# Splitting the last FFN hidden tiles by batch, and redistributing attention normalisation, output scaling and stores over ScalarE, GpSimd and VectorE

A Trainium2 kernel in raw Bass, reviewed for correctness before it was run.

## The reference

~~~python
import numpy as np
import jax
import jax.numpy as jnp
def _softmax(x, axis=-1):
    return jax.nn.softmax(x, axis=axis)
def _gelu(x):
    return jax.nn.gelu(x, approximate=True)
def _silu(x):
    return jax.nn.silu(x)
def _sigmoid(x):
    return jax.nn.sigmoid(x)
def _layernorm(x, axis=-1, eps=1e-05):
    m = jnp.mean(x, axis=axis, keepdims=True)
    v = jnp.var(x, axis=axis, keepdims=True)
    return (x - m) / jnp.sqrt(v + eps)
def _scatter_add(tgt, idx, src, axis=0):
    return tgt.at[idx].add(src)
def _segment_sum(src, seg, n):
    return jax.ops.segment_sum(src, seg, n)
kernel_name = 'mk_flamingo_gated_d1_seqx_r8_7c5b67'
def setup_inputs(seed: int=0):
    np.random.seed(seed)
    _w = jnp.asarray
    def _rec_inputs():
        import jax
        import jax.numpy as jnp
        _rk = jax.random.key(seed)
        x = 7.22e-05 + 1 * jax.random.normal(jax.random.fold_in(_rk, 1), (4, 256, 256), jnp.float32)
        _lenS = 256 - jax.random.randint(jax.random.fold_in(_rk, 7), (4,), 0, max(1, 256 // 4) + 1, jnp.int32)
        _lenS2 = 256 - jax.random.randint(jax.random.fold_in(_rk, 8), (4,), 0, max(1, 256 // 4) + 1, jnp.int32)
        _ctx_1024P = jax.random.normal(jax.random.fold_in(_rk, 11), (4, 16, 128), jnp.float32)
        _ctx_1024c = jax.random.dirichlet(jax.random.fold_in(_rk, 511), 0.3 * jnp.ones((16,), jnp.float32), (4, 256))
        _ctx_1024t = jnp.einsum('bsk,bkd->bsd', _ctx_1024c, _ctx_1024P)
        _ctx_1024t = _ctx_1024t * jax.lax.rsqrt(jnp.mean(jnp.square(_ctx_1024t)) + 1e-12) * 0.953939
        ctx_1024 = 2.81802e-05 + 1.00001 * (_ctx_1024t + 0.3 * jax.random.normal(jax.random.fold_in(_rk, 611), (4, 256, 128), jnp.float32))
        _g = jax.random.normal(jax.random.fold_in(_rk, 9001), (2, 1), jnp.float32)
        _g = jnp.sign(_g) * jnp.maximum(jnp.abs(_g), 1.0) + (_g == 0) * 1.0
        g_xattn = _g[0]
        g_ffn = _g[1]
        return (x, ctx_1024, g_xattn, g_ffn)
    x, ctx_1024, g_xattn, g_ffn = _rec_inputs()
    def _L0_xattn_setup():
        import jax, jax.numpy as jnp
        import numpy as np
        key = jax.random.key(seed)
        ks = jax.random.split(key, 6)
        B, L, N, C, D = (8, 64, 256, 128, 128)
        return {'teacher_logits': jax.random.normal(ks[0], (B, L, N), dtype=jnp.float32), 'teacher_features': jax.random.normal(ks[1], (B, N, C), dtype=jnp.float32), 'Wq': jax.random.normal(ks[2], (D, C), dtype=jnp.float32) * (1.0 / np.sqrt(C)), 'bq': jnp.zeros((D,), dtype=jnp.float32), 'Wk': jax.random.normal(ks[3], (D, C), dtype=jnp.float32) * (1.0 / np.sqrt(C)), 'bk': jnp.zeros((D,), dtype=jnp.float32)}
    _L0_xattn_all = _L0_xattn_setup()
    _L0_xattn_in = {k: v for k, v in _L0_xattn_all.items() if k in ('Wq', 'bq', 'Wk', 'bk')}
    del _L0_xattn_all
    def _L0_ffn_setup():
        import jax, jax.numpy as jnp
        import numpy as np
        BF16 = jnp.bfloat16
        E4M3 = jnp.float8_e4m3fn
        FEATURES = 256
        HIDDEN = 1024
        B, S = (4, 256)
        def _qdot(x, w, out_dtype=BF16):
            return jnp.dot(x.astype(E4M3), w.astype(E4M3), preferred_element_type=out_dtype)
        key = jax.random.key(seed)
        k1, k2, k3 = jax.random.split(key, 3)
        x = jax.random.normal(k1, (B, S, FEATURES), dtype=BF16)
        w_gating = jax.random.normal(k2, (2, FEATURES, HIDDEN), dtype=jnp.float32) / np.sqrt(FEATURES)
        w_linear = jax.random.normal(k3, (HIDDEN, FEATURES), dtype=jnp.float32) / np.sqrt(HIDDEN)
        return {'x': x, 'w_gating': w_gating, 'w_linear': w_linear}
    _L0_ffn_all = _L0_ffn_setup()
    _L0_ffn_in = {k: v for k, v in _L0_ffn_all.items() if k in ('w_gating', 'w_linear')}
    del _L0_ffn_all
    return {'x': x, 'ctx_1024': ctx_1024, 'g_xattn': g_xattn, 'g_ffn': g_ffn, 'L0_xattn_Wq': _L0_xattn_in['Wq'], 'L0_xattn_bq': _L0_xattn_in['bq'], 'L0_xattn_Wk': _L0_xattn_in['Wk'], 'L0_xattn_bk': _L0_xattn_in['bk'], 'L0_ffn_w_gating': _L0_ffn_in['w_gating'], 'L0_ffn_w_linear': _L0_ffn_in['w_linear']}
def reference(x, ctx_1024, g_xattn, g_ffn, L0_xattn_Wq, L0_xattn_bq, L0_xattn_Wk, L0_xattn_bk, L0_ffn_w_gating, L0_ffn_w_linear):
    import jax
    import jax.numpy as jnp
    def _L0_xattn_ref(teacher_logits, teacher_features, Wq, bq, Wk, bk):
        import jax, jax.numpy as jnp
        import numpy as np
        query = jnp.einsum('bnc,dc->bnd', teacher_features, Wq) + bq
        key = jnp.einsum('bnc,dc->bnd', teacher_features, Wk) + bk
        energy = jnp.einsum('bnd,bmd->bnm', query, key)
        attention = jax.nn.softmax(energy, axis=-1)
        x_m = jnp.einsum('bln,bmn->blm', teacher_logits, attention)
        return x_m
    def _L0_ffn_ref(x, w_gating, w_linear):
        import jax, jax.numpy as jnp
        import numpy as np
        BF16 = jnp.bfloat16
        E4M3 = jnp.float8_e4m3fn
        FEATURES = 256
        HIDDEN = 1024
        B, S = (4, 256)
        def _qdot(x, w, out_dtype=BF16):
            return jnp.dot(x.astype(E4M3), w.astype(E4M3), preferred_element_type=out_dtype)
        ff_gate = _qdot(x, w_gating[0])
        gate_value = jax.nn.gelu(ff_gate)
        ff1 = _qdot(x, w_gating[1])
        activations = gate_value * ff1
        outputs = _qdot(activations, w_linear)
        return outputs
    x = x + jnp.tanh(g_xattn[0]) * _L0_xattn_ref(_layernorm(x, axis=-1), ctx_1024, L0_xattn_Wq, L0_xattn_bq, L0_xattn_Wk, L0_xattn_bk)
    x = x + jnp.tanh(g_ffn[0]) * _L0_ffn_ref(_layernorm(x, axis=-1), L0_ffn_w_gating, L0_ffn_w_linear)
    return x
_drawn_inputs = setup_inputs
def setup_inputs(seed=0):
    import zlib
    import numpy as np
    out = dict(_drawn_inputs(seed))
    spreads = {'L0_xattn_bq': (0.0, 0.1), 'L0_xattn_bk': (0.0, 0.1)}
    factors = {}
    for name, (base, spread) in spreads.items():
        noise = np.random.default_rng([zlib.crc32(name.encode()), seed]).standard_normal(out[name].shape)
        drawn = base * np.exp(spread * noise) if base else spread * noise
        out[name] = jnp.asarray(drawn.astype(out[name].dtype))
    for name, factor in factors.items():
        out[name] = (out[name] * factor).astype(out[name].dtype)
    return out
~~~

## The kernel before

This version passed the check below.

~~~python
from contextlib import ExitStack
import concourse.bass as bass
from concourse import mybir
F32 = mybir.dt.float32
F16 = mybir.dt.float16
BF16 = mybir.dt.bfloat16
FP8 = mybir.dt.float8e4
U16 = mybir.dt.uint16
I32 = mybir.dt.int32
ALU = mybir.AluOpType
ACT = mybir.ActivationFunctionType
AX_X = mybir.AxisListType.X
P = 128
ACT_SCALE = 2.0 ** -8
ROUND_TO_E4M3 = 1.5 * 2.0 ** 30
WL_SLOPE = 2.0 ** 20 - 4
WL_OFFSET = 2.0 ** 14
def flamingo_block(nc, params_ctxT, x, xT, w_gating, w_linear, out):
    B, _, LT, D = x.shape
    KC, L = xT.shape[2], xT.shape[3]
    C = params_ctxT.shape[0]
    NPAR = 2 * C + 4
    NWG, _, _, _, WCOLS = w_gating.shape
    HT = w_linear.shape[1]
    assert L == LT * P and D == KC * P and C == P and 2 * L == 512
    JC = WCOLS // P
    GB = 2
    G = B // GB
    TOK = GB * L
    TT = TOK // P
    NAQ = 5
    LAG = 3
    EPS = 1e-5
    WLC = 1
    WARM_UP = 6
    CTX_CUTS = ((0, 1), (1, 2), (2, 4))
    X_AFTER = (3, 5)
    ctx = ExitStack()
    with ctx:
        def sb(name, shape, dt):
            return ctx.enter_context(nc.sbuf_tensor(name, shape, dt))
        def sem(name):
            return ctx.enter_context(nc.semaphore(name))
        par = sb("par", [P, NPAR + B * L], F32)
        wqT, wkT = par[:, 0:P], par[:, P:2 * P]
        bq, bk = par[:, 2 * P:2 * P + 1], par[:, 2 * P + 1:2 * P + 2]
        gates = par[:, 2 * P + 2:2 * P + 4]
        cT = par[:, NPAR:]
        x_sb = sb("x_sb", [P, B, LT, D], F32)
        xT_sb = sb("xT_sb", [P, B, KC, L], F32)
        wg8 = sb("wg8", [P, NWG, KC, 2, WCOLS], FP8)
        wl32 = sb("wl32", [P, HT, D], F32)
        wl_exp = sb("wl_exp", [P, HT, D], F32)
        wl_big = sb("wl_big", [P, HT, D], F32)
        wl_sum = sb("wl_sum", [P, HT, D], F32)
        wl_q = sb("wl_q", [P, HT, D], BF16)
        idle = sb("idle", [P, TOK], BF16)
        table = sb("table", [P, 1], F32)
        ident = sb("ident", [P, P], F32)
        neg_half = sb("neg_half", [P, B, LT], F32)
        tg = sb("tg", [P, 2], F32)
        ntg = sb("ntg", [P, 1], F32)
        yscale = sb("yscale", [P, 1], F32)
        qT = sb("qT", [P, B * L], F32)
        kT = sb("kT", [P, B * L], F32)
        nmax = sb("nmax", [P, B, LT], F32)
        esum = sb("esum", [P, B, LT], F32)
        rsum = sb("rsum", [P, B, LT], F32)
        e = sb("e", [P, B, LT, L], F32)
        attn = sb("attn", [P, B, LT, L], F32)
        attnT = sb("attnT", [P, B, KC, D], F32)
        st1 = sb("st1", [P, B, LT, 6], F32)
        mv1 = sb("mv1", [P, B, LT, 2], F32)
        ve1 = sb("ve1", [P, B, LT], F32)
        r1 = sb("r1", [P, B, LT], F32)
        s1 = sb("s1", [P, B, LT], F32)
        nr1 = sb("nr1", [P, B, LT], F32)
        nms1 = sb("nms1", [P, B, LT], F32)
        xs = sb("xs", [P, B, LT, D], F32)
        x2 = sb("x2", [P, B, LT, D], F32)
        st2 = sb("st2", [P, B, LT, 6], F32)
        mv2 = sb("mv2", [P, B, LT, 2], F32)
        ve2 = sb("ve2", [P, B, LT], F32)
        r2 = sb("r2", [P, B, LT], F32)
        nm2 = sb("nm2", [P, B, LT], F32)
        nmr2 = sb("nmr2", [P, B, LT], F32)
        xh = sb("xh", [P, B, LT, D], F32)
        xq = sb("xq", [P, B // GB, KC, TOK], FP8)
        gl = sb("gl", [P, 2, TOK], BF16)
        ap = sb("ap", [P, 2, TOK], F16)
        aq = sb("aq", [P, NAQ, TOK], F16)
        yo = sb("yo", [P, B, LT, D], F32)
        bank = [ctx.enter_context(nc.psum_tensor(f"bank{i}", [P, 512], F32)) for i in range(8)]
        def halves(t):
            return t[:, :].rearrange("p (a c) -> p a c", a=2)
        q_b = [bank[0], bank[1]]
        k_b = [bank[7], bank[5]]
        enrg = bank[2:6]
        turn_b = [bank[6], bank[1]]
        pv_b = [bank[7], bank[0]]
        gate_b = bank[2:4]
        up_b = bank[4:6]
        y_b = [bank[0:2], bank[6:8]]
        x2_b = [bank[6], bank[1], bank[6], bank[7]]
        s_ctx = [sem(f"s_ctx{c}") for c in range(len(CTX_CUTS))]
        s_x = [sem(f"s_x{b}") for b in range(B)]
        s_xT = [sem(f"s_xT{b}") for b in range(B)]
        s_wg = [sem(f"s_wg{c}") for c in range(NWG)]
        s_wl = [sem(f"s_wl{h}") for h in range(2)]
        ident_zero = sem("ident_zero")
        ident_ready = sem("ident_ready")
        consts_ready = sem("consts_ready")
        gates_ready = sem("gates_ready")
        yscale_ready = sem("yscale_ready")
        idle_ready = sem("idle_ready")
        ntg_ready = sem("ntg_ready")
        q_done = sem("q_done")
        k_done = sem("k_done")
        q_ready = sem("q_ready")
        k_ready = sem("k_ready")
        energy_done = sem("energy_done")
        max_ready = sem("max_ready")
        exp_ready = sem("exp_ready")
        rsum_ready = sem("rsum_ready")
        attn_ready = sem("attn_ready")
        attn_turned = sem("attn_turned")
        attnT_ready = sem("attnT_ready")
        pv_done = sem("pv_done")
        st1_ready = sem("st1_ready")
        mv1_ready = sem("mv1_ready")
        ve1_ready = sem("ve1_ready")
        r1_ready = sem("r1_ready")
        nr1_ready = sem("nr1_ready")
        s1_ready = sem("s1_ready")
        nms1_ready = sem("nms1_ready")
        xs_ready = sem("xs_ready")
        act_xs_ready = sem("act_xs_ready")
        x2_ready = sem("x2_ready")
        st2_ready = sem("st2_ready")
        mv2_ready = sem("mv2_ready")
        ve2_ready = sem("ve2_ready")
        wl_exp_ready = sem("wl_exp_ready")
        wl_big_ready = sem("wl_big_ready")
        wl_sum_ready = sem("wl_sum_ready")
        wl_q_ready = sem("wl_q_ready")
        r2_ready = sem("r2_ready")
        nm2_ready = sem("nm2_ready")
        nmr2_ready = sem("nmr2_ready")
        xh_ready = sem("xh_ready")
        act_xh_ready = sem("act_xh_ready")
        xh_turned = sem("xh_turned")
        xq_ready = sem("xq_ready")
        gate_done = sem("gate_done")
        up_done = sem("up_done")
        gelu_ready = sem("gelu_ready")
        prod_ready = sem("prod_ready")
        aq_ready = sem("aq_ready")
        ffn2_done = sem("ffn2_done")
        y_ready = sem("y_ready")
        s_out = sem("s_out")
        block = ctx.enter_context(nc.Block())
        @block.sync
        def _(sp):
            for c, (b0, b1) in enumerate(CTX_CUTS):
                cols = slice(NPAR + b0 * L if b0 else 0, NPAR + b1 * L)
                sp.dma_start(par[:, cols], params_ctxT[:, cols]).then_inc(s_ctx[c], 16)
            for b in range(B):
                sp.dma_start(x_sb[:, b], x[b]).then_inc(s_x[b], 16)
            def load_w_linear(h):
                half = slice(h * HT // 2, (h + 1) * HT // 2)
                sp.dma_start(wl32[:, half], w_linear[:, half]).then_inc(s_wl[h], 16)
            load_w_linear(0)
            for b in range(B):
                sp.dma_start(xT_sb[:, b], xT[b]).then_inc(s_xT[b], 16)
            load_w_linear(1)
            for k in range(B * LT):
                b, t = divmod(k, LT)
                sp.wait_ge(y_ready, k + 1)
                sp.dma_start(out[b, :, t], yo[:, b, t]).then_inc(s_out, 16)
            sp.wait_ge(s_out, 16 * B * LT)
        @block.gpsimd
        def _(pool):
            nc.gpsimd.memset(neg_half[:, :, :], -0.5).then_inc(consts_ready, 1)
            nc.gpsimd.memset(ident[:, :], 0.0).then_inc(ident_zero, 1)
            pool.wait_ge(ident_zero, 1)
            nc.gpsimd.affine_select(out=ident[:, :], in_=ident[:, :], compare_op=ALU.not_equal, fill=1.0,
                                    base=0, pattern=[[-1, P]], channel_multiplier=1).then_inc(ident_ready, 1)
            def load_w_gating(c):
                pool.dma_start(wg8[:, c], w_gating[c]).then_inc(s_wg[c], 16)
            def shift_x(b):
                pool.wait_ge(nms1_ready, 1)
                for t in range(LT):
                    nc.gpsimd.tensor_scalar(xs[:, b, t], x_sb[:, b, t], 1.0, nms1[:, b, t:t + 1], ALU.mult,
                                            ALU.add).then_inc(xs_ready, 1)
            def scales1():
                pool.wait_ge(mv1_ready, LT * B)
                nc.gpsimd.tensor_scalar(ve1[:, :, :], mv1[:, :, :, 1], EPS, None, ALU.add).then_inc(ve1_ready, 1)
                pool.wait_ge(ve1_ready, 1)
                nc.gpsimd.tensor_tensor(r1[:, :, :], ve1[:, :, :], neg_half[:, :, :], ALU.pow).then_inc(r1_ready, 1)
                pool.wait_ge(r1_ready, 1)
                pool.wait_ge(ntg_ready, 1)
                nc.gpsimd.tensor_scalar(nr1[:, :, :], r1[:, :, :], ntg[:, 0:1], None, ALU.mult).then_inc(nr1_ready, 1)
                nc.gpsimd.tensor_scalar(s1[:, :, :], r1[:, :, :], tg[:, 0:1], None, ALU.mult).then_inc(s1_ready, 1)
                pool.wait_ge(nr1_ready, 1)
                nc.gpsimd.tensor_tensor(nms1[:, :, :], nr1[:, :, :], mv1[:, :, :, 0], ALU.mult).then_inc(nms1_ready, 1)
            def rstd2(b):
                pool.wait_ge(ve2_ready, b + 1)
                nc.gpsimd.tensor_tensor(r2[:, b], ve2[:, b], neg_half[:, 0], ALU.pow).then_inc(r2_ready, 1)
                if b >= 2:
                    pool.wait_ge(r2_ready, b + 1)
                    pool.wait_ge(nm2_ready, b - 1)
                    nc.gpsimd.tensor_tensor(nmr2[:, b], nm2[:, b], r2[:, b], ALU.mult).then_inc(nmr2_ready, 1)
            def round_wl(c):
                q = slice(c * WLC, (c + 1) * WLC)
                flat = lambda t: t[:, q].rearrange("p j d -> p (j d)")
                pool.wait_ge(wl_exp_ready, 2 * c * WLC // HT + 1)
                nc.gpsimd.tensor_scalar(flat(wl_big), flat(wl_exp), WL_SLOPE, WL_OFFSET, ALU.mult,
                                        ALU.add).then_inc(wl_big_ready, 1)
                pool.wait_ge(wl_big_ready, c + 1)
                nc.gpsimd.tensor_tensor(flat(wl_sum), flat(wl_big), flat(wl32), ALU.add).then_inc(wl_sum_ready, 1)
                pool.wait_ge(wl_sum_ready, c + 1)
                nc.gpsimd.tensor_tensor(flat(wl_q), flat(wl_sum), flat(wl_big), ALU.subtract).then_inc(wl_q_ready, 1)
            pool.wait_ge(s_ctx[1], 16)
            for c in range(NWG):
                load_w_gating(c)
            pool.wait_ge(consts_ready, 1)
            scales1()
            shift_x(0)
            shift_x(1)
            round_wl(0)
            rstd2(0)
            rstd2(1)
            round_wl(1)
            rstd2(2)
            round_wl(2)
            rstd2(3)
            for c in range(3, HT // WLC):
                round_wl(c)
        @block.scalar
        def _(act):
            act.wait_ge(s_ctx[0], 16)
            nc.scalar.activation(tg[:, :], gates, ACT.Tanh).then_inc(gates_ready, 1)
            def q_out(b):
                act.wait_ge(q_done, b + 1)
                nc.scalar.activation(qT[:, b * L:(b + 1) * L], q_b[b % 2][:, 0:L], ACT.Identity,
                                     bias=bq).then_inc(q_ready, 1)
            def k_out(b):
                act.wait_ge(k_done, b + 1)
                nc.scalar.activation(kT[:, b * L:(b + 1) * L], k_b[b % 2][:, 0:L], ACT.Identity,
                                     bias=bk).then_inc(k_ready, 1)
            def exps(b):
                act.wait_ge(max_ready, b + 1)
                for t in range(LT):
                    nc.scalar.activation(e[:, b, t], halves(enrg[b])[:, t], ACT.Exp,
                                         bias=nmax[:, b, t:t + 1],
                                         accum_out=esum[:, b, t:t + 1]).then_inc(exp_ready, 1)
            def attn_out(b):
                act.wait_ge(attn_turned, b + 1)
                nc.scalar.copy(attnT[:, b].rearrange("p k d -> p (k d)"), turn_b[b % 2][:, :]).then_inc(attnT_ready, 1)
            def shift_x(b):
                act.wait_ge(nms1_ready, 1)
                for t in range(LT):
                    nc.scalar.activation(xs[:, b, t], x_sb[:, b, t], ACT.Identity,
                                         bias=nms1[:, b, t:t + 1]).then_inc(act_xs_ready, 1)
            def norm2(b):
                act.wait_ge(nmr2_ready, b - 1)
                for t in range(LT):
                    nc.scalar.activation(xh[:, b, t], x2[:, b, t], ACT.Identity, bias=nmr2[:, b, t:t + 1],
                                         scale=r2[:, b, t:t + 1]).then_inc(act_xh_ready, 1)
            def xq_out(b):
                act.wait_ge(xh_turned, b + 1)
                g, o = b // GB, (b % GB) * L
                nc.scalar.activation(xq[:, g, :, o:o + L], halves(x2_b[b]), ACT.Copy,
                                     saturate=False).then_inc(xq_ready, 1)
            def gelu(n):
                act.wait_ge(gate_done, n + 1)
                if n >= 2:
                    act.wait_ge(prod_ready, n - 1)
                nc.scalar.activation(gl[:, n % 2], gate_b[n % 2][:, :], ACT.Gelu_apprx_tanh).then_inc(gelu_ready, 1)
            q_out(0)
            k_out(0)
            q_out(1)
            k_out(1)
            q_out(2)
            k_out(2)
            exps(0)
            q_out(3)
            k_out(3)
            exps(1)
            attn_out(0)
            exps(2)
            attn_out(1)
            exps(3)
            nc.scalar.activation(table[:, :], tg[:, 0:1], ACT.Gelu_apprx_tanh)
            attn_out(2)
            shift_x(2)
            attn_out(3)
            shift_x(3)
            xq_out(0)
            xq_out(1)
            for n in range(G * HT):
                gelu(n)
                if n == X_AFTER[0] - 2:
                    norm2(2)
                if n == X_AFTER[1] - 2:
                    norm2(3)
                if n == X_AFTER[0]:
                    xq_out(2)
                if n == X_AFTER[1]:
                    xq_out(3)
        @block.vector
        def _(dve):
            def stats1(b):
                dve.wait_ge(s_x[b], 16)
                for t in range(LT):
                    nc.vector.bn_stats(st1[:, b, t], x_sb[:, b, t]).then_inc(st1_ready, 1)
                for t in range(LT):
                    dve.wait_ge(st1_ready, LT * b + t + 1)
                    nc.vector.bn_aggr(mv1[:, b, t], st1[:, b, t]).then_inc(mv1_ready, 1)
            def row_max(b):
                dve.wait_ge(energy_done, b + 1)
                nc.vector.tensor_reduce(nmax[:, b], halves(enrg[b]), AX_X, ALU.max,
                                        negate=True).then_inc(max_ready, 1)
            def normalise(b):
                dve.wait_ge(exp_ready, LT * (b + 1))
                nc.vector.reciprocal(rsum[:, b], esum[:, b]).then_inc(rsum_ready, 1)
                dve.wait_ge(rsum_ready, b + 1)
                for t in range(LT):
                    nc.vector.tensor_scalar(attn[:, b, t], e[:, b, t], rsum[:, b, t:t + 1], None,
                                            ALU.mult).then_inc(attn_ready, 1)
            def add_attention(b):
                dve.wait_ge(pv_done, b + 1)
                dve.wait_ge(s1_ready, 1)
                if b < 2:
                    dve.wait_ge(xs_ready, LT * (b + 1))
                else:
                    dve.wait_ge(act_xs_ready, LT * (b - 1))
                for t in range(LT):
                    nc.vector.scalar_tensor_tensor(x2[:, b, t], halves(pv_b[b % 2])[:, t], s1[:, b, t:t + 1], xs[:, b, t],
                                                   ALU.mult, ALU.add).then_inc(x2_ready, 1)
            def stats2(b):
                for t in range(LT):
                    dve.wait_ge(x2_ready, LT * b + t + 1)
                    nc.vector.bn_stats(st2[:, b, t], x2[:, b, t]).then_inc(st2_ready, 1)
                for t in range(LT):
                    dve.wait_ge(st2_ready, LT * b + t + 1)
                    nc.vector.bn_aggr(mv2[:, b, t], st2[:, b, t]).then_inc(mv2_ready, 1)
                dve.wait_ge(mv2_ready, LT * (b + 1))
                nc.vector.tensor_scalar(ve2[:, b], mv2[:, b, :, 1], EPS, None, ALU.add).then_inc(ve2_ready, 1)
                if b >= 2:
                    nc.vector.tensor_scalar(nm2[:, b], mv2[:, b, :, 0], -1.0, None, ALU.mult).then_inc(nm2_ready, 1)
            def norm2(b):
                dve.wait_ge(r2_ready, b + 1)
                for t in range(LT):
                    nc.vector.tensor_scalar(xh[:, b, t], x2[:, b, t], mv2[:, b, t, 0:1], r2[:, b, t:t + 1],
                                            ALU.subtract, ALU.mult).then_inc(xh_ready, 1)
            def wl_exponents(h):
                dve.wait_ge(s_wl[h], 16)
                half = slice(h * HT // 2, (h + 1) * HT // 2)
                nc.vector.tensor_scalar(wl_exp[:, half].bitcast(I32), wl32[:, half].bitcast(I32), 0x7F800000, None,
                                        ALU.bitwise_and).then_inc(wl_exp_ready, 1)
            whole = slice(0, TOK)
            def batch(i):
                return slice(i * L, (i + 1) * L)
            def product(n, toks):
                dve.wait_ge(up_done, n + 1)
                dve.wait_ge(gelu_ready, n + 1)
                if n >= 2:
                    dve.wait_ge(aq_ready, n - 1)
                nc.vector.scalar_tensor_tensor(ap[:, n % 2, toks], up_b[n % 2][:, toks], ACT_SCALE,
                                               gl[:, n % 2, toks], ALU.mult, ALU.mult).then_inc(prod_ready, 1)
            def round_product(n, toks):
                dve.wait_ge(prod_ready, n + 1 + (toks.start > 0))
                if n >= NAQ:
                    dve.wait_ge(ffn2_done, n - NAQ + 1)
                nc.vector.tensor_scalar(aq[:, n % NAQ, toks].bitcast(U16), ap[:, n % 2, toks].bitcast(U16),
                                        ROUND_TO_E4M3, ROUND_TO_E4M3, ALU.add, ALU.subtract).then_inc(aq_ready, 1)
            def finish(g, i, t):
                b = GB * g + i
                dve.wait_ge(ffn2_done, HT * (g + 1) + g * i)
                nc.vector.scalar_tensor_tensor(yo[:, b, t], halves(y_b[g][i])[:, t], yscale[:, 0:1], x2[:, b, t],
                                               ALU.mult, ALU.add).then_inc(y_ready, 1)
            nc.vector.memset(idle[:, :], 0.0).then_inc(idle_ready, 1)
            dve.wait_ge(gates_ready, 1)
            nc.vector.tensor_scalar(ntg[:, :], tg[:, 0:1], -1.0, None, ALU.mult).then_inc(ntg_ready, 1)
            nc.vector.tensor_scalar(yscale[:, :], tg[:, 1:2], 1.0 / ACT_SCALE, None, ALU.mult).then_inc(yscale_ready, 1)
            for b in range(B - 1):
                stats1(b)
            row_max(0)
            stats1(B - 1)
            row_max(1)
            normalise(0)
            wl_exponents(0)
            row_max(2)
            normalise(1)
            row_max(3)
            normalise(2)
            wl_exponents(1)
            normalise(3)
            for b in range(2):
                add_attention(b)
                stats2(b)
            norm2(0)
            norm2(1)
            add_attention(2)
            stats2(2)
            add_attention(3)
            dve.wait_ge(yscale_ready, 1)
            for n in range(G * HT - 1):
                product(n, whole)
                round_product(n, whole)
                if n == 0:
                    stats2(3)
                if n == HT + LAG:
                    finish(0, 0, 0)
                if n == HT + LAG + 1:
                    finish(0, 0, 1)
                    finish(0, 1, 0)
                if n == HT + LAG + 2:
                    finish(0, 1, 1)
            for i in range(GB):
                product(G * HT - 1, batch(i))
                round_product(G * HT - 1, batch(i))
            for k in range(TT):
                finish(1, *divmod(k, LT))
        @block.tensor
        def _(pe):
            pe.wait_ge(idle_ready, 1)
            for i in range(WARM_UP):
                nc.tensor.matmul(turn_b[0][:, :], idle[:, 0:P], idle[:, :], start=True, stop=True)
            def project_q(b):
                pe.wait_ge(s_ctx[min(b, len(CTX_CUTS) - 1)], 16)
                if b >= 2:
                    pe.wait_ge(q_ready, b - 1)
                nc.tensor.matmul(q_b[b % 2][:, 0:L], wqT, cT[:, b * L:(b + 1) * L], start=True,
                                 stop=True).then_inc(q_done, 1)
            def project_k(b):
                if b >= 2:
                    pe.wait_ge(k_ready, b - 1)
                nc.tensor.matmul(k_b[b % 2][:, 0:L], wkT, cT[:, b * L:(b + 1) * L], start=True,
                                 stop=True).then_inc(k_done, 1)
            def energy(b):
                pe.wait_ge(q_ready, b + 1)
                pe.wait_ge(k_ready, b + 1)
                for t in range(LT):
                    m = b * L + t * P
                    mm = nc.tensor.matmul(halves(enrg[b])[:, t], qT[:, m:m + P], kT[:, b * L:(b + 1) * L],
                                          start=True, stop=True)
                mm.then_inc(energy_done, 1)
            def turn(to, src):
                for k in range(KC):
                    for t in range(LT):
                        mm = nc.tensor.transpose(halves(to)[:, k, t * P:(t + 1) * P],
                                                 src[:, t, k * P:(k + 1) * P], ident[:, :])
                return mm
            def turn_attention(b):
                if b == 0:
                    pe.wait_ge(ident_ready, 1)
                pe.wait_ge(attn_ready, LT * (b + 1))
                if b >= 2:
                    pe.wait_ge(attnT_ready, b - 1)
                if b == 1:
                    pe.wait_ge(q_ready, B)
                turn(turn_b[b % 2], attn[:, b]).then_inc(attn_turned, 1)
            def attend(b, tiles=range(LT)):
                pe.wait_ge(attnT_ready, b + 1)
                pe.wait_ge(s_xT[b], 16)
                if b < 2:
                    pe.wait_ge(q_ready if b else k_ready, 3)
                if b >= 2:
                    pe.wait_ge(x2_ready, LT * (b - 1))
                for t in tiles:
                    for k in range(KC):
                        mm = nc.tensor.matmul(halves(pv_b[b % 2])[:, t], xT_sb[:, b, k, t * P:(t + 1) * P],
                                              attnT[:, b, k], start=(k == 0), stop=(k == KC - 1))
                if t == LT - 1:
                    mm.then_inc(pv_done, 1)
            def turn_x2(b):
                if b < 2:
                    pe.wait_ge(xh_ready, LT * (b + 1))
                else:
                    pe.wait_ge(act_xh_ready, LT * (b - 1))
                if b < 2:
                    pe.wait_ge(attnT_ready, B - 1 + b)
                elif b == 2:
                    pe.wait_ge(xq_ready, 1)
                else:
                    pe.wait_ge(x2_ready, LT * 3)
                turn(x2_b[b], xh[:, b]).then_inc(xh_turned, 1)
            def ffn1(n):
                g, j = divmod(n, HT)
                if j == 0:
                    pe.wait_ge(xq_ready, GB * (g + 1))
                if n == 0:
                    pe.wait_ge(exp_ready, LT * B)
                if g == 0 and j % JC == 0:
                    pe.wait_ge(s_wg[j // JC], 16)
                c, o = j // JC, (j % JC) * P
                if n >= 2:
                    pe.wait_ge(gelu_ready, n - 1)
                for k in range(KC):
                    mm = nc.tensor.matmul(gate_b[n % 2][:, :], wg8[:, c, k, 0, o:o + P], xq[:, g, k],
                                          start=(k == 0), stop=(k == KC - 1))
                mm.then_inc(gate_done, 1)
                if n >= 2:
                    pe.wait_ge(prod_ready, n - 1)
                for k in range(KC):
                    mm = nc.tensor.matmul(up_b[n % 2][:, :], wg8[:, c, k, 1, o:o + P], xq[:, g, k],
                                          start=(k == 0), stop=(k == KC - 1))
                mm.then_inc(up_done, 1)
            def ffn2(n, banks=range(GB)):
                g, j = divmod(n, HT)
                pe.wait_ge(aq_ready, n + 1 + (banks[0] > 0))
                if g == 0 and j % WLC == 0:
                    pe.wait_ge(wl_q_ready, j // WLC + 1)
                if n == 0:
                    pe.wait_ge(x2_ready, LT * B)
                    pe.wait_ge(xq_ready, 2)
                if n == HT:
                    pe.wait_ge(xq_ready, B)
                for i, t in ((i, t) for i in banks for t in range(LT)):
                    mm = nc.tensor.matmul(halves(y_b[g][i])[:, t], aq[:, n % NAQ, (i * LT + t) * P:(i * LT + t + 1) * P],
                                          wl_q[:, j], start=(j == 0 and t == 0), stop=(j == HT - 1),
                                          skip_group_check=True)
                mm.then_inc(ffn2_done, 1)
            project_q(0)
            project_k(0)
            project_q(1)
            project_k(1)
            energy(0)
            project_q(2)
            project_k(2)
            energy(1)
            project_q(3)
            project_k(3)
            energy(2)
            turn_attention(0)
            energy(3)
            turn_attention(1)
            attend(0)
            turn_attention(2)
            attend(1)
            turn_attention(3)
            attend(2)
            attend(3, [0])
            turn_x2(0)
            turn_x2(1)
            attend(3, [1])
            for n in range(G * HT):
                ffn1(n)
                if n >= LAG:
                    ffn2(n - LAG)
                if n == X_AFTER[0]:
                    turn_x2(2)
                if n == X_AFTER[1]:
                    turn_x2(3)
            for n in range(G * HT - LAG, G * HT - 1):
                ffn2(n)
            for i in range(GB):
                ffn2(G * HT - 1, [i])
def kernel(x, ctx_1024, g_xattn, g_ffn, L0_xattn_Wq, L0_xattn_bq, L0_xattn_Wk, L0_xattn_bk,
           L0_ffn_w_gating, L0_ffn_w_linear):
    import numpy as np
    import concourse.bacc as bacc
    from concourse.bass_utils import run_bass_kernel_spmd
    x, ctx_1024, g_xattn, g_ffn, wq, bq, wk, bk, wg, wl = (
        np.asarray(a) for a in (x, ctx_1024, g_xattn, g_ffn, L0_xattn_Wq, L0_xattn_bq, L0_xattn_Wk, L0_xattn_bk,
                                L0_ffn_w_gating, L0_ffn_w_linear))
    B, L, D = x.shape
    C = ctx_1024.shape[2]
    H = wg.shape[2]
    NWG = 4
    cols = [wq.T, wk.T, bq[:, None], bk[:, None], np.broadcast_to(g_xattn[None, :], (P, 1)),
            np.broadcast_to(g_ffn[None, :], (P, 1))]
    arrays = {
        "params_ctxT": np.concatenate(cols + [ctx_1024.transpose(2, 0, 1).reshape(C, B * L)], axis=1),
        "x": x.reshape(B, L // P, P, D).transpose(0, 2, 1, 3),
        "xT": x.transpose(0, 2, 1).reshape(B, D // P, P, L).transpose(0, 2, 1, 3),
        "w_gating": wg.reshape(2, D // P, P, NWG, H // NWG).transpose(3, 2, 1, 0, 4),
        "w_linear": wl.reshape(H // P, P, D).transpose(1, 0, 2),
    }
    arrays = {k: np.ascontiguousarray(v) for k, v in arrays.items()}
    nc = bacc.Bacc("TRN2", target_bir_lowering=False, num_devices=1)
    args = [nc.dram_tensor(k, v.shape, mybir.dt.from_np(v.dtype), kind="ExternalInput").ap()
            for k, v in arrays.items()]
    out = nc.dram_tensor("out", (B, P, L // P, D), F32, kind="ExternalOutput").ap()
    flamingo_block(nc, *args, out)
    r = run_bass_kernel_spmd(nc, [arrays], core_ids=[0])
    y = r.results[0]["out"]
    return y.transpose(0, 2, 1, 3).reshape(B, L, D)
~~~

## The change

The change shortens the tail of the kernel and takes work off VectorE. The FFN loop now walks a `STEPS` list in which the last two hidden tiles of the second group run one batch at a time, so batch 2 finishes while batch 3 is still computing. ScalarE scales the finished outputs of batches 0 to 2 and GpSimd adds the residual, while VectorE finishes only batch 3. GpSimd also takes the last attention normalisation, and the final two stores move to the ScalarE DMA queue.

~~~diff
--- before.py
+++ after.py
@@ -33,8 +33,12 @@
     EPS = 1e-5
     WLC = 1
     WARM_UP = 6
     CTX_CUTS = ((0, 1), (1, 2), (2, 4))
+    SPLIT = 2
+    STEPS = [divmod(n, HT) + (0, GB) for n in range(G * HT - SPLIT)]
+    STEPS += [(G - 1, j, i, i + 1) for i in range(GB) for j in range(HT - SPLIT, HT)]
+    S = len(STEPS)
     X_AFTER = (3, 5)
     ctx = ExitStack()
     with ctx:
         def sb(name, shape, dt):
@@ -88,8 +92,9 @@
         xq = sb("xq", [P, B // GB, KC, TOK], FP8)
         gl = sb("gl", [P, 2, TOK], BF16)
         ap = sb("ap", [P, 2, TOK], F16)
         aq = sb("aq", [P, NAQ, TOK], F16)
+        ys = sb("ys", [P, B, LT, D], F32)
         yo = sb("yo", [P, B, LT, D], F32)
         bank = [ctx.enter_context(nc.psum_tensor(f"bank{i}", [P, 512], F32)) for i in range(8)]
         def halves(t):
             return t[:, :].rearrange("p (a c) -> p a c", a=2)
@@ -122,8 +127,9 @@
         max_ready = sem("max_ready")
         exp_ready = sem("exp_ready")
         rsum_ready = sem("rsum_ready")
         attn_ready = sem("attn_ready")
+        pool_attn_ready = sem("pool_attn_ready")
         attn_turned = sem("attn_turned")
         attnT_ready = sem("attnT_ready")
         pv_done = sem("pv_done")
         st1_ready = sem("st1_ready")
@@ -155,10 +161,14 @@
         gelu_ready = sem("gelu_ready")
         prod_ready = sem("prod_ready")
         aq_ready = sem("aq_ready")
         ffn2_done = sem("ffn2_done")
+        scaled_ready = sem("scaled_ready")
+        pool_y_ready = sem("pool_y_ready")
         y_ready = sem("y_ready")
         s_out = sem("s_out")
+        def last_step(b):
+            return max(s for s, (g, _, i0, i1) in enumerate(STEPS) if GB * g + i0 <= b < GB * g + i1)
         block = ctx.enter_context(nc.Block())
         @block.sync
         def _(sp):
             for c, (b0, b1) in enumerate(CTX_CUTS):
@@ -172,11 +182,11 @@
             load_w_linear(0)
             for b in range(B):
                 sp.dma_start(xT_sb[:, b], xT[b]).then_inc(s_xT[b], 16)
             load_w_linear(1)
-            for k in range(B * LT):
+            for k in range((B - 1) * LT):
                 b, t = divmod(k, LT)
-                sp.wait_ge(y_ready, k + 1)
+                sp.wait_ge(pool_y_ready, k + 1)
                 sp.dma_start(out[b, :, t], yo[:, b, t]).then_inc(s_out, 16)
             sp.wait_ge(s_out, 16 * B * LT)
         @block.gpsimd
         def _(pool):
@@ -209,8 +219,17 @@
                 if b >= 2:
                     pool.wait_ge(r2_ready, b + 1)
                     pool.wait_ge(nm2_ready, b - 1)
                     nc.gpsimd.tensor_tensor(nmr2[:, b], nm2[:, b], r2[:, b], ALU.mult).then_inc(nmr2_ready, 1)
+            def normalise(b):
+                pool.wait_ge(rsum_ready, b + 1)
+                for t in range(LT):
+                    nc.gpsimd.tensor_scalar(attn[:, b, t], e[:, b, t], rsum[:, b, t:t + 1], 1.0, ALU.mult,
+                                            ALU.mult).then_inc(pool_attn_ready, 1)
+            def add_residual(k):
+                b, t = divmod(k, LT)
+                pool.wait_ge(scaled_ready, b + 1)
+                nc.gpsimd.tensor_tensor(yo[:, b, t], ys[:, b, t], x2[:, b, t], ALU.add).then_inc(pool_y_ready, 1)
             def round_wl(c):
                 q = slice(c * WLC, (c + 1) * WLC)
                 flat = lambda t: t[:, q].rearrange("p j d -> p (j d)")
                 pool.wait_ge(wl_exp_ready, 2 * c * WLC // HT + 1)
@@ -227,16 +246,19 @@
             scales1()
             shift_x(0)
             shift_x(1)
             round_wl(0)
+            normalise(B - 1)
             rstd2(0)
             rstd2(1)
             round_wl(1)
             rstd2(2)
             round_wl(2)
             rstd2(3)
             for c in range(3, HT // WLC):
                 round_wl(c)
+            for k in range(LT * (B - 1)):
+                add_residual(k)
         @block.scalar
         def _(act):
             act.wait_ge(s_ctx[0], 16)
             nc.scalar.activation(tg[:, :], gates, ACT.Tanh).then_inc(gates_ready, 1)
@@ -271,13 +293,23 @@
                 act.wait_ge(xh_turned, b + 1)
                 g, o = b // GB, (b % GB) * L
                 nc.scalar.activation(xq[:, g, :, o:o + L], halves(x2_b[b]), ACT.Copy,
                                      saturate=False).then_inc(xq_ready, 1)
-            def gelu(n):
-                act.wait_ge(gate_done, n + 1)
-                if n >= 2:
-                    act.wait_ge(prod_ready, n - 1)
-                nc.scalar.activation(gl[:, n % 2], gate_b[n % 2][:, :], ACT.Gelu_apprx_tanh).then_inc(gelu_ready, 1)
+            def gelu(s):
+                _, _, i0, i1 = STEPS[s]
+                toks = slice(i0 * L, i1 * L)
+                act.wait_ge(gate_done, s + 1)
+                if s >= 2:
+                    act.wait_ge(prod_ready, s - 1)
+                nc.scalar.activation(gl[:, s % 2, toks], gate_b[s % 2][:, toks],
+                                     ACT.Gelu_apprx_tanh).then_inc(gelu_ready, 1)
+            def scale_out(b):
+                g, i = divmod(b, GB)
+                act.wait_ge(ffn2_done, last_step(b) + 1)
+                if b == 0:
+                    act.wait_ge(yscale_ready, 1)
+                nc.scalar.activation(ys[:, b].rearrange("p t d -> p (t d)"), y_b[g][i][:, :], ACT.Copy,
+                                     scale=yscale[:, 0:1]).then_inc(scaled_ready, 1)
             q_out(0)
             k_out(0)
             q_out(1)
             k_out(1)
@@ -297,18 +329,26 @@
             attn_out(3)
             shift_x(3)
             xq_out(0)
             xq_out(1)
-            for n in range(G * HT):
-                gelu(n)
-                if n == X_AFTER[0] - 2:
+            for s in range(S):
+                gelu(s)
+                if s == X_AFTER[0] - 2:
                     norm2(2)
-                if n == X_AFTER[1] - 2:
+                if s == X_AFTER[1] - 2:
                     norm2(3)
-                if n == X_AFTER[0]:
+                if s == X_AFTER[0]:
                     xq_out(2)
-                if n == X_AFTER[1]:
+                if s == X_AFTER[1]:
                     xq_out(3)
+                if s == HT + LAG:
+                    scale_out(0)
+                if s == HT + LAG + 1:
+                    scale_out(1)
+            scale_out(2)
+            for t in range(LT):
+                act.wait_ge(y_ready, t + 1)
+                act.dma_start(out[B - 1, :, t], yo[:, B - 1, t]).then_inc(s_out, 16)
         @block.vector
         def _(dve):
             def stats1(b):
                 dve.wait_ge(s_x[b], 16)
@@ -320,11 +360,13 @@
             def row_max(b):
                 dve.wait_ge(energy_done, b + 1)
                 nc.vector.tensor_reduce(nmax[:, b], halves(enrg[b]), AX_X, ALU.max,
                                         negate=True).then_inc(max_ready, 1)
-            def normalise(b):
+            def invert_sum(b):
                 dve.wait_ge(exp_ready, LT * (b + 1))
                 nc.vector.reciprocal(rsum[:, b], esum[:, b]).then_inc(rsum_ready, 1)
+            def normalise(b):
+                invert_sum(b)
                 dve.wait_ge(rsum_ready, b + 1)
                 for t in range(LT):
                     nc.vector.tensor_scalar(attn[:, b, t], e[:, b, t], rsum[:, b, t:t + 1], None,
                                             ALU.mult).then_inc(attn_ready, 1)
@@ -358,29 +400,31 @@
                 dve.wait_ge(s_wl[h], 16)
                 half = slice(h * HT // 2, (h + 1) * HT // 2)
                 nc.vector.tensor_scalar(wl_exp[:, half].bitcast(I32), wl32[:, half].bitcast(I32), 0x7F800000, None,
                                         ALU.bitwise_and).then_inc(wl_exp_ready, 1)
-            whole = slice(0, TOK)
-            def batch(i):
-                return slice(i * L, (i + 1) * L)
-            def product(n, toks):
-                dve.wait_ge(up_done, n + 1)
-                dve.wait_ge(gelu_ready, n + 1)
-                if n >= 2:
-                    dve.wait_ge(aq_ready, n - 1)
-                nc.vector.scalar_tensor_tensor(ap[:, n % 2, toks], up_b[n % 2][:, toks], ACT_SCALE,
-                                               gl[:, n % 2, toks], ALU.mult, ALU.mult).then_inc(prod_ready, 1)
-            def round_product(n, toks):
-                dve.wait_ge(prod_ready, n + 1 + (toks.start > 0))
-                if n >= NAQ:
-                    dve.wait_ge(ffn2_done, n - NAQ + 1)
-                nc.vector.tensor_scalar(aq[:, n % NAQ, toks].bitcast(U16), ap[:, n % 2, toks].bitcast(U16),
+            def product(s):
+                _, _, i0, i1 = STEPS[s]
+                toks = slice(i0 * L, i1 * L)
+                dve.wait_ge(up_done, s + 1)
+                dve.wait_ge(gelu_ready, s + 1)
+                if s >= 2:
+                    dve.wait_ge(aq_ready, s - 1)
+                nc.vector.scalar_tensor_tensor(ap[:, s % 2, toks], up_b[s % 2][:, toks], ACT_SCALE,
+                                               gl[:, s % 2, toks], ALU.mult, ALU.mult).then_inc(prod_ready, 1)
+            def round_product(s):
+                _, _, i0, i1 = STEPS[s]
+                toks = slice(i0 * L, i1 * L)
+                dve.wait_ge(prod_ready, s + 1)
+                if s >= NAQ:
+                    dve.wait_ge(ffn2_done, s - NAQ + 1)
+                nc.vector.tensor_scalar(aq[:, s % NAQ, toks].bitcast(U16), ap[:, s % 2, toks].bitcast(U16),
                                         ROUND_TO_E4M3, ROUND_TO_E4M3, ALU.add, ALU.subtract).then_inc(aq_ready, 1)
-            def finish(g, i, t):
-                b = GB * g + i
-                dve.wait_ge(ffn2_done, HT * (g + 1) + g * i)
-                nc.vector.scalar_tensor_tensor(yo[:, b, t], halves(y_b[g][i])[:, t], yscale[:, 0:1], x2[:, b, t],
-                                               ALU.mult, ALU.add).then_inc(y_ready, 1)
+            def finish(b):
+                g, i = divmod(b, GB)
+                dve.wait_ge(ffn2_done, last_step(b) + 1)
+                for t in range(LT):
+                    nc.vector.scalar_tensor_tensor(yo[:, b, t], halves(y_b[g][i])[:, t], yscale[:, 0:1],
+                                                   x2[:, b, t], ALU.mult, ALU.add).then_inc(y_ready, 1)
             nc.vector.memset(idle[:, :], 0.0).then_inc(idle_ready, 1)
             dve.wait_ge(gates_ready, 1)
             nc.vector.tensor_scalar(ntg[:, :], tg[:, 0:1], -1.0, None, ALU.mult).then_inc(ntg_ready, 1)
             nc.vector.tensor_scalar(yscale[:, :], tg[:, 1:2], 1.0 / ACT_SCALE, None, ALU.mult).then_inc(yscale_ready, 1)
@@ -395,9 +439,9 @@
             normalise(1)
             row_max(3)
             normalise(2)
             wl_exponents(1)
-            normalise(3)
+            invert_sum(B - 1)
             for b in range(2):
                 add_attention(b)
                 stats2(b)
             norm2(0)
@@ -405,25 +449,14 @@
             add_attention(2)
             stats2(2)
             add_attention(3)
             dve.wait_ge(yscale_ready, 1)
-            for n in range(G * HT - 1):
-                product(n, whole)
-                round_product(n, whole)
-                if n == 0:
+            for s in range(S):
+                product(s)
+                round_product(s)
+                if s == 1:
                     stats2(3)
-                if n == HT + LAG:
-                    finish(0, 0, 0)
-                if n == HT + LAG + 1:
-                    finish(0, 0, 1)
-                    finish(0, 1, 0)
-                if n == HT + LAG + 2:
-                    finish(0, 1, 1)
-            for i in range(GB):
-                product(G * HT - 1, batch(i))
-                round_product(G * HT - 1, batch(i))
-            for k in range(TT):
-                finish(1, *divmod(k, LT))
+            finish(B - 1)
         @block.tensor
         def _(pe):
             pe.wait_ge(idle_ready, 1)
             for i in range(WARM_UP):
@@ -455,9 +488,12 @@
                 return mm
             def turn_attention(b):
                 if b == 0:
                     pe.wait_ge(ident_ready, 1)
-                pe.wait_ge(attn_ready, LT * (b + 1))
+                if b < B - 1:
+                    pe.wait_ge(attn_ready, LT * (b + 1))
+                else:
+                    pe.wait_ge(pool_attn_ready, LT)
                 if b >= 2:
                     pe.wait_ge(attnT_ready, b - 1)
                 if b == 1:
                     pe.wait_ge(q_ready, B)
@@ -486,43 +522,44 @@
                     pe.wait_ge(xq_ready, 1)
                 else:
                     pe.wait_ge(x2_ready, LT * 3)
                 turn(x2_b[b], xh[:, b]).then_inc(xh_turned, 1)
-            def ffn1(n):
-                g, j = divmod(n, HT)
+            def ffn1(s):
+                g, j, i0, i1 = STEPS[s]
+                toks = slice(i0 * L, i1 * L)
                 if j == 0:
                     pe.wait_ge(xq_ready, GB * (g + 1))
-                if n == 0:
+                if s == 0:
                     pe.wait_ge(exp_ready, LT * B)
                 if g == 0 and j % JC == 0:
                     pe.wait_ge(s_wg[j // JC], 16)
                 c, o = j // JC, (j % JC) * P
-                if n >= 2:
-                    pe.wait_ge(gelu_ready, n - 1)
+                if s >= 2:
+                    pe.wait_ge(gelu_ready, s - 1)
                 for k in range(KC):
-                    mm = nc.tensor.matmul(gate_b[n % 2][:, :], wg8[:, c, k, 0, o:o + P], xq[:, g, k],
+                    mm = nc.tensor.matmul(gate_b[s % 2][:, toks], wg8[:, c, k, 0, o:o + P], xq[:, g, k, toks],
                                           start=(k == 0), stop=(k == KC - 1))
                 mm.then_inc(gate_done, 1)
-                if n >= 2:
-                    pe.wait_ge(prod_ready, n - 1)
+                if s >= 2:
+                    pe.wait_ge(prod_ready, s - 1)
                 for k in range(KC):
-                    mm = nc.tensor.matmul(up_b[n % 2][:, :], wg8[:, c, k, 1, o:o + P], xq[:, g, k],
+                    mm = nc.tensor.matmul(up_b[s % 2][:, toks], wg8[:, c, k, 1, o:o + P], xq[:, g, k, toks],
                                           start=(k == 0), stop=(k == KC - 1))
                 mm.then_inc(up_done, 1)
-            def ffn2(n, banks=range(GB)):
-                g, j = divmod(n, HT)
-                pe.wait_ge(aq_ready, n + 1 + (banks[0] > 0))
+            def ffn2(s):
+                g, j, i0, i1 = STEPS[s]
+                pe.wait_ge(aq_ready, s + 1)
                 if g == 0 and j % WLC == 0:
                     pe.wait_ge(wl_q_ready, j // WLC + 1)
-                if n == 0:
+                if s == 0:
                     pe.wait_ge(x2_ready, LT * B)
                     pe.wait_ge(xq_ready, 2)
-                if n == HT:
+                if s == HT:
                     pe.wait_ge(xq_ready, B)
-                for i, t in ((i, t) for i in banks for t in range(LT)):
-                    mm = nc.tensor.matmul(halves(y_b[g][i])[:, t], aq[:, n % NAQ, (i * LT + t) * P:(i * LT + t + 1) * P],
-                                          wl_q[:, j], start=(j == 0 and t == 0), stop=(j == HT - 1),
-                                          skip_group_check=True)
+                for i, t in ((i, t) for i in range(i0, i1) for t in range(LT)):
+                    m = (i * LT + t) * P
+                    mm = nc.tensor.matmul(halves(y_b[g][i])[:, t], aq[:, s % NAQ, m:m + P], wl_q[:, j],
+                                          start=(j == 0 and t == 0), stop=(j == HT - 1), skip_group_check=True)
                 mm.then_inc(ffn2_done, 1)
             project_q(0)
             project_k(0)
             project_q(1)
@@ -545,20 +582,18 @@
             attend(3, [0])
             turn_x2(0)
             turn_x2(1)
             attend(3, [1])
-            for n in range(G * HT):
-                ffn1(n)
-                if n >= LAG:
-                    ffn2(n - LAG)
-                if n == X_AFTER[0]:
+            for s in range(S):
+                ffn1(s)
+                if s >= LAG:
+                    ffn2(s - LAG)
+                if s == X_AFTER[0]:
                     turn_x2(2)
-                if n == X_AFTER[1]:
+                if s == X_AFTER[1]:
                     turn_x2(3)
-            for n in range(G * HT - LAG, G * HT - 1):
-                ffn2(n)
-            for i in range(GB):
-                ffn2(G * HT - 1, [i])
+            for s in range(S - LAG, S):
+                ffn2(s)
 def kernel(x, ctx_1024, g_xattn, g_ffn, L0_xattn_Wq, L0_xattn_bq, L0_xattn_Wk, L0_xattn_bk,
            L0_ffn_w_gating, L0_ffn_w_linear):
     import numpy as np
     import concourse.bacc as bacc
~~~

## The check

The check is the build for the chip, then a run in the instruction-level simulator with its race detector on. The run must end, and the outputs must be finite and agree with the reference within bounds. The ways it can end:

A. it passes
B. a data race: two accesses to the same memory (SBUF, PSUM or DRAM) that nothing orders, a PSUM bank conflict among them
C. a semaphore race: a wait that different increments can meet, or an increment or clear that is not ordered with a wait and can change what the wait sees
D. deadlock or hang: instructions wait on each other for ever, whether the build finds the cycle, the simulator stops, or the run times out
E. NaN or inf turns up in an output or on the way
F. wrong values: finite, but they differ from the reference by more than the check allows
G. a read of memory that was never written or still holds another tile's data, or an access out of bounds
H. the build refuses the kernel: no space, an operand or instruction that the hardware rules do not allow, or a check of the builder such as low-precision accumulation
I. the chip stops the program with an error

## The review, before the run

**Step table.** With HT=8, G=2, GB=2 and SPLIT=2, `STEPS` has 14 full steps. Four half steps follow: (1,6,0,1), (1,7,0,1), (1,6,1,2), (1,7,1,2). So S=18, and `last_step` gives 7, 7, 15, 17 for b=0..3. Every (g, j, i) occurs once, and within each batch j=0 comes first and j=7 last.

**FFN semaphores.** `gate_done`, `up_done`, `gelu_ready`, `prod_ready`, `aq_ready` and `ffn2_done` each rise once per step, to 18.
- Gate bank s%2 is rewritten after `gelu_ready >= s-1`, so gelu(s-2) has read it.
- Up bank and `gl` reuse wait for `prod_ready >= s-1`. `ap` reuse waits for `aq_ready >= s-1`.
- `aq` slot s%5 waits for `ffn2_done >= s-4`. For s=17 that is 13, so ffn2(12), the last user of slot 2, is done.
- PE issues ffn1(17), ffn2(14), then ffn2(15..17). None of these waits needs a later instruction.

**Half-step layout.** Step 16 writes columns 256:512 of gate, up, `gl`, `ap` and `aq`. ffn2 reads `m = (i*LT+t)*P` = 256 and 384. The halves match, and no reader touches an unwritten half.

**PSUM accumulation.** The Trainium skill's PSUM page says a starting matmul clears the written bits of the whole bank on the quadrants it writes. In y banks 6 and 7, `start` occurs only at j=0, t=0 (step 8), so t=1 overwrites and later steps add. Half steps never start a y bank. A start on half of a gate or up bank harms nothing, because its previous contents were already consumed.

**Bank sharing.**
- `scale_out(0)` and `scale_out(1)` read banks 0 and 1 after `ffn2_done >= 8`, while PE writes banks 2–7.
- `scale_out(2)` reads bank 6 after 16. The remaining ffn2(16) and ffn2(17) write only bank 7.
- `finish(3)` reads bank 7 after 18.

**ScalarE order.** `scale_out(0)` follows gelu(11). PE issues ffn2(7) before ffn1(11), so that wait cannot block the loop.

**Attention batch 3.** GpSimd waits for `rsum_ready >= 4`. That reciprocal waited for `exp_ready >= 8`, so `e[:, 3]` is ordered transitively. PE waits for `pool_attn_ready` = LT = 2, and `attn_ready` now reaches 6 with a largest wait of 6. VectorE issues `invert_sum(3)` before add_attention(0), so GpSimd placing normalise(3) ahead of rstd2(0) makes no cycle.

**Moved `stats2(3)`.** It now follows step 1. norm2(3) on ScalarE follows gelu(3) and needs `nmr2_ready >= 2`. GpSimd's rstd2(3) needs `ve2_ready >= 4`, which depends only on products 0 and 1. PE reaches turn_x2(3) at s=5. No loop of waits forms.

**Outputs.** add_residual waits for `scaled_ready >= b+1`. `x2` is ordered through ffn2(0), which waits for `x2_ready >= 8`. `yo` regions are disjoint: GpSimd writes b<3 and VectorE writes b=3. SP waits on `pool_y_ready` 1..6 and ScalarE on `y_ready` 1..2. There are 6+2 stores, and the single wait on `s_out` is 128, the full total, so it does not matter that two queues raise it.

**Build.** `ys` adds 8 KiB per partition, for roughly 150 KiB in total, and there are about 71 semaphores. The fp32 GpSimd operations touch only SBUF. `ys[:, b].rearrange("p t d -> p (t d)")` is [128, 512], matching the bank.

**Numerics.** The half steps keep the same products and accumulation order within a batch. Scale then add remains fp32.

**Least trusted place.** `ACT.Copy` with `scale=yscale[:, 0:1]` combines that function with a pointer scale, which the earlier kernel used only with Identity. The skill's ScalarE page allows scale as a per-partition pointer and lists a plain copy among the engine's operations. The second doubt is `s_out` raised from two DMA queues.

Chances: A 88%, B 3%, C 2%, D 2%, E 0.5%, F 2%, G 0.5%, H 1.5%, I 0.5%.

Forecast: A

## The result

The version passed the check.

## Which parts matter

Each of these was run through the same check:

- the change without its part at lines 490 to 560 (from `def ffn1(n):`) of the kernel before: deadlocked ("DeadlockException: Deadlock detected! / simulate(): machine quiescent with 11 timeline(s) still parked — deadlock: /   core 0 I-182: parked on SemWait { wait: SyncWait { sync_type: semaphore, id: 167, ant_name: Some("scaled_ready"), wait_mode: sem_ge_imm, wait_value: Some(3), wait_reg: None }, receive_overhead_ns: 35 }")

## Why

The riskiest part is the new step count. `STEPS` has 14 full steps and four half steps, so S=18. ScalarE, VectorE and PE all loop over it: `for s in range(S)`, plus `for s in range(S - LAG, S)` for the last three ffn2 calls. Each step raises `gate_done`, `up_done`, `gelu_ready`, `prod_ready`, `aq_ready` and `ffn2_done` once, so each ends at 18 and every wait of s+1 can be met.

The run with PE's old FFN code left in place decides this point. That code calls `ffn1(n)` 16 times, so `gate_done` and `up_done` stop at 16.
- On ScalarE, gelu(16) waits for `gate_done` 17. `scale_out(2)` stands after that loop in ScalarE's code, so `scaled_ready` stops at 2.
- On GpSimd, `add_residual(4)` is the first call with b=2 and waits for 3. That is the printed park: "scaled_ready" with `wait_value: Some(3)`.
- VectorE would stop at product(16), waiting for `up_done` 17. PE would stop at its last call, `ffn2(15, [1])`, waiting for `aq_ready` 17.

The message names only the GpSimd wait. The other stops are counted from the code.

**Position of `scale_out(0)`.** It follows gelu(11) on ScalarE. PE issues ffn1(10), ffn2(7), ffn1(11) in that order, and gelu(11) needs ffn1(11). The wait for `ffn2_done` 8 is therefore always in reach. Placed after gelu(7), it would hang: PE's ffn1(10) stands before ffn2(7) and waits for `gelu_ready` 9, which gelu(8) raises, and gelu(8) would stand behind the wait (not run).

**Bank 6.** `last_step(2)` is 15, so `scale_out(2)` waits for 16 completions. ffn2(16) and ffn2(17) write only bank 7. A wait one lower would let ScalarE read bank 6 while ffn2(15) could still write it (not run).

**Accumulation.** `start=(j == 0 and t == 0)` fires only at step 8 for y banks 6 and 7, so no half step clears a partial sum. `if s == HT` still means group 1, tile 0, because only the end of group 1 is split.

**Attention batch 3.** PE waits for `pool_attn_ready`, LT = 2, and GpSimd raises it twice. VectorE now raises `attn_ready` only 6 times, so keeping the old wait of 8 would hang PE (not run). GpSimd runs `normalise(B - 1)` before any `rstd2`. Behind `rstd2(2)` it would hang: that call needs attend(2), which stands after `turn_attention(3)` on PE (not run).

**Moved `stats2(3)`.** VectorE runs it after step 1, before product(2). ScalarE runs `norm2(3)` after gelu(3) and before gelu(4), and it needs this result by way of `rstd2(3)`. Moved to `s == 4`, it would close a cycle: product(4) needs gelu(4), which stands behind `norm2(3)` (not run).

**Outputs.** GpSimd writes `yo` for b<3 and VectorE for b=3. SP and ScalarE each wait on the matching semaphore before storing. The eight stores raise `s_out` to 128, and the only wait on it is for 128, so no partial count is trusted.

**Not settled.** The passing run and the one left-out part pin the step count. No run isolates the bank order, the attention move, the `stats2(3)` move or the split of stores. No speed is shown.

## On a chip

A simulator pass gives no chip timing, so it does not show that the tail became shorter. It also leaves open whether `ACT.Copy` with the pointer scale `yscale[:, 0:1]` gives the same values on silicon: the Trainium skill's page on ScalarE activation tables says the compiler back end handles Copy's operands specially, and nothing shown measures this combination.

## The review in hindsight

The forecast was right. The deciding step was the enumeration: 14 full steps, then "Four half steps follow", and S=18, followed by "once per step, to 18" for six semaphores. The left-out-part run bears this out, because 16 steps on PE against 18 elsewhere stops the kernel.

The checks on `last_step`, bank 6 against bank 7, and the `attn_ready` maximum of 6 also match the code. The review's "No loop of waits forms" for `stats2(3)` is correct, but it does not say how far the call could move; the limit is before product(4) on VectorE.

Its two named doubts, Copy with a pointer scale and `s_out` raised from two queues, did not fail the check.

## What to carry to other kernels

When a loop shared by several engines changes its number of trips, count each semaphore's total increments per engine and compare it with the largest wait everywhere. One engine left at 16 trips against 18 stopped the whole kernel, and the printed wait was GpSimd's, on a semaphore that ScalarE raises, not PE. Trace such a parked wait back in code order to the first instruction that cannot be met. When work moves to another engine, check both the count left on the old semaphore and the place of the new work in its queue.
